# A change to a kernel

A Trainium2 kernel in Tile for eight cores. Each change is traced through the code before it is run; then its result is given, and at the end why.

## The inputs

From the reference program:

~~~python
kernel_name = 'mk_hybrid_d1_jaxref_r4_33d7ad'
~~~

The reference program's inputs, by name, type and shape, before any split over the cores:

~~~text
L0_attn_a_x: bfloat16 [8, 1024, 256]
L0_attn_a_wq: bfloat16 [256, 256]
L0_attn_a_bq: bfloat16 [256]
L0_attn_a_wk: bfloat16 [256, 256]
L0_attn_a_bk: bfloat16 [256]
L0_attn_a_wv: bfloat16 [256, 256]
L0_attn_a_bv: bfloat16 [256]
L0_attn_a_wo: bfloat16 [256, 256]
L0_attn_a_bo: bfloat16 [256]
L0_attn_a_w3d: bfloat16 [3, 256]
L0_attn_a_b3d: bfloat16 [3]
L0_attn_b_Wkqv: bfloat16 [16, 256, 48]
L0_attn_b_bkqv: bfloat16 [16, 48]
L0_ffn_W_r: bfloat16 [256, 256]
L0_ffn_W_k: bfloat16 [256, 256]
L0_ffn_W_v: bfloat16 [256, 256]
L0_ffn_mu_r: bfloat16 [256]
L0_ffn_mu_k: bfloat16 [256]
~~~

## The kernel

This version passes the check below.

~~~python
import concourse.bass as bass
import concourse.tile as tile
from concourse import mybir
F = mybir.ActivationFunctionType
A = mybir.AluOpType
AX = mybir.AxisListType
f32 = mybir.dt.float32
bf = mybir.dt.bfloat16
GROUPS = [list(range(8))]
EPS = 1e-5
def input_shard_spec():
    return {"L0_attn_a_x": (("core_a", "core_b", "hbm"), None, None)}
class K:
    def __init__(self, tc, ins, outs):
        self.tc, self.nc, self.ins, self.outs = tc, tc.nc, ins, outs
    def dep(self, later, earlier, why="order"):
        self.tc.add_manual_dep(
            later.ins, earlier.ins.name,
            mybir.DependencyInfo(mybir.DependencyClass.NoSync, mybir.DependencyReason.DATA),
            reason=why)
    def cp(self, eng, out, in_):
        return self.nc.scalar.copy(out, in_) if eng == "a" else self.nc.vector.tensor_copy(out, in_)
    def load(self):
        nc, c, ins = self.nc, self.c, self.ins
        x = ins["L0_attn_a_x"].rearrange("o (t p) d -> p (o t) d", p=128)
        self.x1 = c.tile([128, 8, 256], bf, name="x1")
        for b in range(4):
            nc.sync.dma_start(out=self.x1[:, 2 * b:2 * b + 2, :], in_=x[:, 2 * b:2 * b + 2, :])
        self.w3 = c.tile([3, 256], bf, name="w3")
        nc.scalar.dma_start(out=self.w3[:], in_=ins["L0_attn_a_w3d"][:, :])
        self.nat, self.cols = {}, {}
        def nat(n, key):
            t = c.tile([128, 2, 256], bf, name="nat_" + n)
            nc.scalar.dma_start(out=t[:], in_=ins[key].rearrange("(c p) d -> p c d", p=128))
            self.nat[n] = t
        def col(n, key):
            t = c.tile([128, 2], bf, name="col_" + n)
            nc.sync.dma_start(out=t[:], in_=ins[key].rearrange("(c p) -> p c", p=128))
            self.cols[n] = t
        nat("wo", "L0_attn_a_wo")
        nat("wv", "L0_attn_a_wv")
        col("bv", "L0_attn_a_bv")
        self.bo = c.tile([1, 256], bf, name="bo")
        nc.sync.dma_start(out=self.bo[:], in_=ins["L0_attn_a_bo"].rearrange("(o d) -> o d", o=1))
        col("muk", "L0_ffn_mu_k")
        col("mur", "L0_ffn_mu_r")
        nat("wk", "L0_ffn_W_k")
        nat("wr", "L0_ffn_W_r")
        nat("wz", "L0_ffn_W_v")
        self.bk = c.tile([1, 16, 48], bf, name="bk")
        nc.sync.dma_start(out=self.bk[:], in_=ins["L0_attn_b_bkqv"].rearrange("(o h) f -> o h f", o=1))
        self.wq_nat = c.tile([128, 2, 16, 48], bf, name="wq_nat")
        wsrc = ins["L0_attn_b_Wkqv"].rearrange("h (c p) f -> p c h f", p=128)
        for cc in range(2):
            nc.sync.dma_start(out=self.wq_nat[:, cc], in_=wsrc[:, cc])
    def consts(self):
        nc, c = self.nc, self.c
        nc.scalar.preload_act_table_set("sqrt_and_others")
        idt = c.tile([128, 128], bf, name="idt")
        nc.vector.memset(idt[:], 1.0)
        nc.gpsimd.affine_select(idt[:], idt[:], pattern=[[1, 128]], compare_op=A.is_equal, fill=0.0,
                                base=0, channel_multiplier=-1)
        self.idt = idt
        self.mhalf = c.tile([128, 8], f32, name="mhalf")
        nc.vector.memset(self.mhalf[:], -0.5)
        self.RQ = c.tile([128, 8, 18], bf, name="RQ")
        self.RK = c.tile([128, 8, 18], bf, name="RK")
        nc.vector.memset(self.RQ[:], 1.0)
        nc.vector.memset(self.RK[:], 1.0)
        self.Vp = c.tile([128, 8, 257], bf, name="Vp")
        nc.vector.memset(self.Vp[:, :, 256:257], 1.0)
    def consts_late(self):
        nc, c = self.nc, self.c
        self.e0 = c.tile([128, 128], bf, name="e0")
        nc.gpsimd.memset(self.e0[:], 0.0)
        nc.gpsimd.memset(self.e0[0:1, :], 1.0)
        self.xnT = []
        for l in range(2):
            t = c.tile([128, 2, 1026], bf, name=f"xnT_f{l}")
            nc.gpsimd.memset(t[:, :, 0:2], 0.0)
            self.xnT.append(t)
        self.V = c.tile([128, 8, 16, 17], bf, name="V")
        nc.gpsimd.memset(self.V[:, :, :, 16:17], 1.0)
    def transposed(self, name):
        nc = self.nc
        src = self.nat[name]
        p = self.pm.tile([128, 2, 256], bf, tag="m", name="wT_ps")
        for dc in range(2):
            for cc in range(2):
                nc.tensor.transpose(p[:, cc, dc * 128:dc * 128 + 128], src[:, dc, cc * 128:cc * 128 + 128], self.idt[:])
        return p
    def weights_a(self):
        nc, c = self.nc, self.c
        p = self.pm.tile([128, 2, 4], bf, tag="m", name="w3_ps")
        for cc in range(2):
            nc.tensor.transpose(p[:, cc, 0:3], self.w3[:, cc * 128:cc * 128 + 128], self.idt[0:3, 0:3])
        self.w3T = c.tile([128, 2, 3], bf, name="w3T")
        nc.vector.tensor_copy(self.w3T[:], p[:, :, 0:3])
    def weights_vo1(self):
        nc, c = self.nc, self.c
        p = self.transposed("wo")
        self.woT = c.tile([128, 2, 256], bf, name="woT")
        nc.scalar.copy(self.woT[:], p[:])
    def weights_vo2(self):
        nc, c = self.nc, self.c
        woT = self.woT
        p = self.pm.tile([128, 2, 256], f32, tag="m", name="wvo_ps")
        for cc in range(2):
            for ec in range(2):
                nc.tensor.matmul(p[:, cc, :], lhsT=self.nat["wv"][:, ec, cc * 128:cc * 128 + 128], rhs=woT[:, ec, :],
                                 start=ec == 0, stop=ec == 1)
        self.wvo = c.tile([128, 2, 256], bf, name="wvo")
        nc.scalar.copy(self.wvo[:], p[:])
        pb = self.pm.tile([1, 256], f32, tag="m", name="ba_ps")
        for ec in range(2):
            nc.tensor.matmul(pb[:], lhsT=self.cols["bv"][:, ec:ec + 1], rhs=woT[:, ec, :], start=ec == 0, stop=False)
        nc.tensor.matmul(pb[:], lhsT=self.idt[0:1, 0:1], rhs=self.bo[:], start=False, stop=True)
        self.ba = c.tile([128, 256], bf, name="ba")
        nc.gpsimd.memset(self.ba[:], 0.0)
        nc.scalar.copy(self.ba[0:1, :], pb[:])
    def weights_ffn1(self, k):
        nc, c = self.nc, self.c
        n, mu = (("wk", "muk"), ("wr", "mur"))[k]
        m32 = c.tile([128, 2, 2], f32, name="mu_" + n)
        nc.gpsimd.tensor_copy(m32[:, 0, :], self.cols[mu][:])
        nc.gpsimd.tensor_scalar(m32[:, 1, :], self.cols[mu][:], -1.0, 1.0, A.mult, A.add)
        p = self.transposed(n)
        w = c.tile([128, 2, 2, 256], bf, name="fw_" + n)
        for s in range(2):
            for cc in range(2):
                nc.scalar.activation(w[:, s, cc, :], p[:, cc, :], F.Copy, scale=m32[:, s, cc:cc + 1])
        self.fw[n] = w
    def weights_ffn2(self):
        nc, c = self.nc, self.c
        p = self.transposed("wz")
        w = c.tile([128, 2, 256], bf, name="fw_wz")
        nc.scalar.activation(w[:], p[:], F.Copy, scale=0.5)
        self.fw["wz"] = w
    def weights_qkv(self):
        nc, c = self.nc, self.c
        self.wv_ = c.tile([128, 3, 2, 256], bf, name="wkqv")
        for f in range(3):
            for cc in range(2):
                nc.gpsimd.tensor_copy(self.wv_[:, f, cc].rearrange("p (h f) -> p h f", f=16),
                                      self.wq_nat[:, cc, :, 16 * f:16 * f + 16])
        self.bV = c.tile([128, 256], bf, name="bV")
        nc.gpsimd.memset(self.bV[:], 0.0)
        nc.gpsimd.tensor_copy(self.bV[0:1].rearrange("p (h f) -> p h f", f=16), self.bk[:, :, 32:48])
        bq = c.tile([1, 256], bf, name="bq")
        nc.gpsimd.tensor_copy(bq[:].rearrange("p (h f) -> p h f", f=16), self.bk[:, :, 16:32])
        ind = c.tile([128, 8], bf, name="ind")
        nc.gpsimd.memset(ind[:], 0.25)
        nc.gpsimd.affine_select(ind[:], ind[:], pattern=[[-16, 8]], compare_op=A.is_ge, fill=0.0, base=0,
                                channel_multiplier=1)
        nc.gpsimd.affine_select(ind[:], ind[:], pattern=[[16, 8]], compare_op=A.is_ge, fill=0.0, base=15,
                                channel_multiplier=-1)
        self.mq = c.tile([128, 2], f32, name="mq")
        nc.vector.reduce_sum(self.mq[:], ind[:].rearrange("p (r e) -> p e r", e=2), axis=AX.X)
        pb = self.pm.tile([128, 2], f32, tag="m", name="bq_ps")
        for g in range(2):
            nc.tensor.matmul(pb[:, g:g + 1], lhsT=bq[:, 128 * g:128 * g + 128], rhs=self.e0[0:1, 0:1], start=True, stop=True)
        self.bQ = c.tile([128, 2, 2], f32, name="bQ")
        nc.vector.tensor_tensor(self.bQ[:], pb[:, :, None].broadcast_to([128, 2, 2]),
                                self.mq[:, None, :].broadcast_to([128, 2, 2]), A.mult)
    def stats(self, x, nt, tag=""):
        nc, w = self.nc, self.w
        st = w.tile([128, 2, 6], f32, tag="st" + tag, name="st")
        mv = w.tile([128, 2, 2], f32, tag="mv" + tag, name="mv")
        rs = w.tile([128, 2], f32, tag="rs" + tag, name="rs")
        ve = w.tile([128, 2], f32, tag="ve" + tag, name="ve")
        for t in range(nt):
            nc.vector.bn_stats(st[:, t, :], x[t])
        for t in range(nt):
            nc.vector.bn_aggr(mv[:, t, :], st[:, t, :])
        nc.vector.tensor_scalar(ve[:, 0:nt], mv[:, 0:nt, 1], EPS, None, A.add)
        nc.gpsimd.tensor_tensor(rs[:, 0:nt], ve[:, 0:nt], self.mhalf[:, 0:nt], A.pow)
        return mv, rs
    def normT(self, x, nt, dst, ms, evac="d", tag="m"):
        nc, w = self.nc, self.w
        mv, rs = ms
        p = self.pm.tile([128, 2, 256], bf, tag="m", name="lnT_ps")
        for t in range(nt):
            xn = w.tile([128, 256], bf, tag="xn", name="xn")
            nc.vector.tensor_scalar(xn[:], x[t], mv[:, t, 0:1], rs[:, t:t + 1], A.subtract, A.mult)
            for cc in range(2):
                nc.tensor.transpose(p[:, cc, t * 128:t * 128 + 128], xn[:, cc * 128:cc * 128 + 128], self.idt[:])
        self.cp(evac, dst, p[:, :, 0:nt * 128])
    def ln(self, x, nt, dst, evac="d"):
        self.normT(x, nt, dst, self.stats(x, nt), evac)
    def pos(self):
        nc, w = self.nc, self.w
        nt = 8
        p = self.pm.tile([128, nt, 3], f32, tag="m", name="pos_ps")
        for t in range(nt):
            for cc in range(2):
                a = 128 * t
                nc.tensor.matmul(p[:, t, :], lhsT=self.aT[:, cc, a:a + 128], rhs=self.w3T[:, cc], start=cc == 0, stop=cc == 1)
        Q, R = self.RQ, self.RK
        Qv = Q[:, :, 0:12].rearrange("p t (a b j) -> p t a b j", a=2, b=2)
        Rv = R[:, :, 0:12].rearrange("p t (a b j) -> p t b a j", a=2, b=2)
        pb = p[:, :, None, :].broadcast_to([128, nt, 2, 3])
        pt = w.tile([128, nt, 3], f32, tag="ptl", name="ptl")
        pq = w.tile([128, nt, 3], f32, tag="pq", name="pq")
        sv = w.tile([128, nt, 1], f32, tag="sv", name="sv")
        sr = w.tile([128, nt, 1], f32, tag="sr", name="sr")
        nc.vector.tensor_copy(Qv[:, :, 0], pb)
        nc.vector.tensor_tensor(Qv[:, :, 1], pb, Qv[:, :, 0], A.subtract)
        nc.vector.tensor_tensor(pt[:], Qv[:, :, 0, 0], Qv[:, :, 1, 0], A.add)
        nc.vector.tensor_scalar(Rv[:, :, 0], Qv[:, :, 0], -2.0, None, A.mult)
        nc.vector.tensor_tensor(pq[:], pt[:], pt[:], A.mult)
        nc.vector.tensor_scalar(Rv[:, :, 1], Qv[:, :, 1], -2.0, None, A.mult)
        nc.vector.reduce_sum(sv[:], pq[:], axis=AX.X)
        nc.vector.tensor_copy(Q[:, :, 12:13], sv[:])
        nc.vector.tensor_tensor(sr[:], sv[:], Q[:, :, 12:13], A.subtract)
        nc.vector.tensor_copy(Q[:, :, 13:14], sr[:])
        nc.vector.tensor_tensor(Q[:, :, 14:15], sr[:], Q[:, :, 13:14], A.subtract)
        nc.vector.tensor_copy(R[:, :, 15:18], Q[:, :, 12:15])
    def posT(self, b):
        nc = self.nc
        ps = self.pm.tile([18, 2, 256], bf, tag="m", name="posT_ps")
        for t in range(2):
            i = 2 * b + t
            nc.tensor.transpose(ps[:, 0, 128 * t:128 * t + 128], self.RQ[:, i], self.idt[:])
            nc.tensor.transpose(ps[:, 1, 128 * t:128 * t + 128], self.RK[:, i], self.idt[:])
        self.cp("d" if b % 2 == 0 else "a", self.RT[:, :, 256 * b:256 * b + 256], ps[:])
    def g_vproj(self, b, e):
        nc = self.nc
        p = self.pm.tile([128, 2, 256], f32, tag="m", name="vp_ps")
        for t in range(2):
            for cc in range(2):
                nc.tensor.matmul(p[:, t, :], lhsT=self.aT[:, cc, 256 * b + 128 * t:256 * b + 128 * t + 128],
                                 rhs=self.wvo[:, cc, :], start=cc == 0, stop=False)
            nc.tensor.matmul(p[:, t, :], lhsT=self.e0[:], rhs=self.ba[:], start=False, stop=True)
            yield 768, 0
        self.cp(e, self.Vp[:, 2 * b:2 * b + 2, 0:256], p[:])
    def dist(self, b):
        nc, w = self.nc, self.w
        n = 512 * b + 384
        d = self.c.tile([128, n], f32, name=f"dist{b}")
        out = []
        blocks = [(j, 256 * b, 256, 256 * j) for j in range(2 * b + 1)] + [(2 * b + 1, 256 * b + 128, 128, 256 * (2 * b + 1))]
        for lo in range(0, n, 1024):
            hi = min(n, lo + 1024)
            s = self.ps.tile([128, 1024], f32, tag="s", name="sq_ps")
            for (j, q0, nq, off) in blocks:
                if lo <= off < hi:
                    nc.tensor.matmul(s[:, off - lo:off - lo + nq], lhsT=self.RT[:, 1, 128 * j:128 * j + 128],
                                     rhs=self.RT[:, 0, q0:q0 + nq], start=True, stop=True)
            nc.vector.tensor_scalar(d[:, lo:hi], s[:, 0:hi - lo], 0.0, None, A.max)
            out.append(nc.scalar.activation(d[:, lo:hi], d[:, lo:hi], F.Sqrt))
        self.d[b] = d
        return out
    def expa(self, b):
        nc = self.nc
        n = 512 * b + 384
        P = self.c.tile([128, n], bf, name=f"Pa{b}")
        out = [nc.scalar.activation(P[:], self.d[b][:], F.Exp, scale=-0.25)]
        for t in range(2):
            off = 256 * (2 * b) if t == 0 else 256 * (2 * b + 1)
            nc.gpsimd.affine_select(P[:, off:off + 128], P[:, off:off + 128], pattern=[[1, 128]], compare_op=A.is_ge,
                                    fill=0.0, base=0, channel_multiplier=-1)
        self.Pa[b] = P
        return out
    def g_ava(self, b):
        nc, w = self.nc, self.w
        P = self.Pa[b]
        mvs = self.lnbufs(2)
        for t in range(2):
            i = 2 * b + t
            o = self.pm.tile([128, 257], f32, tag="m", name="oa_ps")
            for j in range(i + 1):
                off = 256 * j + 128 * t if j <= 2 * b else 256 * j
                nc.tensor.matmul(o[:], lhsT=P[:, off:off + 128], rhs=self.Vp[:, j, :], start=j == 0, stop=j == i)
                if j % 3 == 2 and j < i:
                    yield 768, 0
            yield 257 * (i % 3 + 1), 0
            rd = w.tile([128, 1], f32, tag="rd", name="rd")
            nc.vector.reciprocal(rd[:], o[:, 256:257])
            nc.vector.scalar_tensor_tensor(self.x2[:, i, :], o[:, 0:256], rd[:], self.x1[:, i, :], A.mult, A.add)
    def lnbufs(self, nt):
        return None
    def g_ln(self, x, nt, dst, e):
        ms = self.stats(x, nt)
        yield 0, 2600 if nt == 2 else 1900
        nc, w = self.nc, self.w
        mv, rs = ms
        p = self.pm.tile([128, 2, 256], bf, tag="m", name="lnT_ps")
        xns = []
        for t in range(nt):
            xn = w.tile([128, 256], bf, tag="xn", name="xn")
            nc.vector.tensor_scalar(xn[:], x[t], mv[:, t, 0:1], rs[:, t:t + 1], A.subtract, A.mult)
            xns.append(xn)
        yield 0, 300
        for t in range(nt):
            for cc in range(2):
                nc.tensor.transpose(p[:, cc, t * 128:t * 128 + 128], xns[t][:, cc * 128:cc * 128 + 128], self.idt[:])
        yield 256 * nt, 0
        self.cp(e, dst, p[:, :, 0:nt * 128])
        yield 0, 700
    def g_ffn(self, l, xin, xout, i0, nt, e):
        nc, w = self.nc, self.w
        T = self.xnT[l]
        n = nt * 128
        t0 = 2 + 128 * i0
        yield from self.g_ln([xin[:, i0 + t, :] for t in range(nt)], nt, T[:, :, t0:t0 + n], e)
        pk = self.pm.tile([128, 2, 256], f32, tag="m", name="k_ps")
        q = 0
        for m in range(2):
            for s in range(2):
                for cc in range(2):
                    nc.tensor.matmul(pk[:, m, 0:n], lhsT=self.fw["wk"][:, s, cc, 128 * m:128 * m + 128],
                                     rhs=T[:, cc, t0 - s:t0 - s + n], start=(s == 0 and cc == 0), stop=(s == 1 and cc == 1))
                    q += n
                    if q >= 768:
                        yield q, 0
                        q = 0
        kr = w.tile([128, 2, n], bf, tag="kr", name="kr")
        if e == "a":
            nc.scalar.activation(kr[:], pk[:, :, 0:n], F.Relu)
        else:
            nc.vector.tensor_scalar(kr[:], pk[:, :, 0:n], 0.0, None, A.max)
        k2 = w.tile([128, 2, n], bf, tag="k2", name="k2")
        nc.vector.tensor_tensor(k2[:], kr[:], kr[:], A.mult)
        pr = self.pm.tile([128, 2, 256], f32, tag="m", name="r_ps")
        for t in range(nt):
            for s in range(2):
                for cc in range(2):
                    a = t0 - s + 128 * t
                    nc.tensor.matmul(pr[:, t, :], lhsT=T[:, cc, a:a + 128], rhs=self.fw["wr"][:, s, cc, :],
                                     start=(s == 0 and cc == 0), stop=(s == 1 and cc == 1))
                    q += 256
                    if q >= 768:
                        yield q, 0
                        q = 0
        if q:
            yield q, 0
        th = w.tile([128, nt, 256], bf, tag="th", name="th")
        act = nc.scalar.activation(th[:], pr[:, 0:nt, :], F.Tanh, scale=0.5)
        if l == 0:
            self.later.append(act)
        pv = self.pm.tile([128, 2, 256], f32, tag="m", name="v_ps")
        for t in range(nt):
            for m in range(2):
                nc.tensor.matmul(pv[:, t, :], lhsT=k2[:, m, 128 * t:128 * t + 128], rhs=self.fw["wz"][:, m, :],
                                 start=m == 0, stop=m == 1)
            yield 512, 0
        u = w.tile([128, nt, 256], bf, tag="u", name="u")
        nc.vector.scalar_tensor_tensor(u[:], th[:], 1.0, pv[:, 0:nt, :], A.add, A.mult)
        nc.vector.tensor_tensor(xout, u[:], xin[:, i0:i0 + nt, :], A.add)
    def g_qkv(self, b, e):
        nc = self.nc
        sl = slice(256 * b, 256 * b + 256)
        yield from self.g_ln([self.x3[:, 2 * b + t, :] for t in range(2)], 2, self.bT[:, :, sl], e)
        wk, wq, wv = self.wv_[:, 0], self.wv_[:, 1], self.wv_[:, 2]
        pq = self.pm.tile([128, 2, 256], f32, tag="m", name="qq_ps")
        for g in range(2):
            for cc in range(2):
                nc.tensor.matmul(pq[:, g, :], lhsT=wq[:, cc, 128 * g:128 * g + 128], rhs=self.bT[:, cc, sl],
                                 start=cc == 0, stop=cc == 1)
            yield 512, 0
        for g in range(2):
            for h in range(2):
                if e == "a" and g == 1:
                    nc.scalar.activation(self.QT[:, g, h, sl], pq[:, g, :], F.Identity, bias=self.bQ[:, g, h:h + 1],
                                         scale=self.mq[:, h:h + 1])
                else:
                    nc.vector.tensor_scalar(self.QT[:, g, h, sl], pq[:, g, :], self.mq[:, h:h + 1], self.bQ[:, g, h:h + 1],
                                            A.mult, A.add)
        pk = self.pm.tile([128, 2, 256], f32, tag="m", name="kk_ps")
        for g in range(2):
            for cc in range(2):
                nc.tensor.matmul(pk[:, g, :], lhsT=wk[:, cc, 128 * g:128 * g + 128], rhs=self.bT[:, cc, sl],
                                 start=cc == 0, stop=cc == 1)
            yield 512, 0
        self.cp(e, self.KT[:, :, sl], pk[:])
        p = self.pm.tile([128, 2, 256], f32, tag="m", name="vv_ps")
        for t in range(2):
            for cc in range(2):
                a = 256 * b + 128 * t
                nc.tensor.matmul(p[:, t, :], lhsT=self.bT[:, cc, a:a + 128], rhs=wv[:, cc, :], start=cc == 0, stop=False)
            nc.tensor.matmul(p[:, t, :], lhsT=self.e0[:], rhs=self.bV[:], start=False, stop=True)
            yield 768, 0
        self.cp(e, self.V[:, 2 * b:2 * b + 2, :, 0:16], p[:].rearrange("p t (h f) -> p t h f", f=16))
        yield 0, 600
    def g_layer1(self, b, e):
        yield from self.g_vproj(b, e)
        self.later.extend(self.expa(b))
        yield 0, 1200 + 400 * b
        yield from self.g_ava(b)
        yield from self.g_ffn(0, self.x2, self.x3[:, 2 * b:2 * b + 2, :], 2 * b, 2, e)
        yield from self.g_qkv(b, e)
        self.done.add(b)
    def steps(self):
        out = []
        for i in range(8):
            for P in range(2):
                for jj in range(i + 1):
                    out.append((i, i if jj == 0 else jj - 1, P))
        return out
    def score(self, st):
        i, j, P = st
        qs, ks = slice(128 * i, 128 * i + 128), slice(128 * j, 128 * j + 128)
        s = self.ps.tile([128, 2, 2, 256], f32, tag="s", name="s_ps")
        for g in range(2):
            for r in range(2):
                rg = 2 * P + r
                rows = slice(32 * rg, 32 * rg + 32)
                self.nc.tensor.matmul(s[:, r, g, :], lhsT=self.KT[rows, g, ks], rhs=self.QT[rows, g, :, qs],
                                      start=True, stop=True, tile_position=(32 * rg, 0))
        return s
    def expb(self, st, s):
        i, j, P = st
        nc = self.nc
        p = self.pp.tile([128, 8, 128], bf, tag="p", name="p")
        nc.scalar.activation(p[:].rearrange("p h q -> p (h q)"), s[:].rearrange("p r g n -> p (r g n)"), F.Exp)
        if j == i:
            nc.gpsimd.affine_select(p[:], p[:], pattern=[[0, 8], [1, 128]], compare_op=A.is_ge, fill=0.0, base=0,
                                    channel_multiplier=-1)
        return p
    def avb(self, st, p):
        i, j, P = st
        nc, w = self.nc, self.w
        if self.avcnt.get(i, 0) == 0:
            self.av = self.pa.tile([128, 16, 17], f32, tag="av", name="av")
        n = self.avcnt.get(i, 0)
        self.avcnt[i] = n + 1
        total = 2 * (i + 1)
        av = self.av
        for r in range(2):
            for g in range(2):
                for e in range(2):
                    h = 8 * g + 2 * (2 * P + r) + e
                    q = 4 * r + 2 * g + e
                    nc.tensor.matmul(av[:, h, :], lhsT=p[:, q, :], rhs=self.V[:, j, h, :],
                                     start=n == 0 and q == 0, stop=n == total - 1 and q == 7, skip_group_check=True)
        if n == total - 1:
            rd = w.tile([128, 16], f32, tag="rdb", name="rdb")
            nc.vector.reciprocal(rd[:], av[:, :, 16])
            o = w.tile([128, 256], bf, tag="ob", name="ob")
            nc.vector.tensor_tensor(o[:].rearrange("p (h f) -> p h f", f=16), av[:, :, 0:16],
                                    rd[:, :, None].broadcast_to([128, 16, 16]), A.mult)
            nc.vector.tensor_tensor(self.x4[:, i, :], o[:], self.x3[:, i, :], A.add)
            self.tiles_done.add(i)
    def g_out(self, cc, k, i0, nt):
        yield from self.g_ffn(1, self.x4, self.x5[k][:], i0, nt, "d")
        self.gather(cc, k, i0, nt)
    def dummy(self, n):
        if self.fill is None:
            self.fill = self.pa.tile([128, 512], f32, tag="av", name="fill")
        for _ in range(n):
            self.nc.tensor.matmul(self.fill[:], lhsT=self.idt[:], rhs=self.x1[:, 0:2, :], start=True, stop=True)
    def main(self, cc):
        self.done, self.tiles_done, self.avcnt, self.fill = set(), set(), {}, None
        steps = self.steps()
        RATE = 0.52
        pe = act = 0.0
        work = [[self.g_layer1(b, "a" if b < 2 else "d"), 0.0, b] for b in range(4)]
        outs = list(enumerate(self.chunks))
        pend = []
        free = [0.0, 0.0]
        nexts = 0
        while work or nexts < len(steps) or pend or outs:
            while outs and all(t in self.tiles_done for t in range(outs[0][1][0], sum(outs[0][1]))):
                k, (i0, nt) = outs.pop(0)
                work.append([self.g_out(cc, k, i0, nt), pe + 1000, 10 + k])
            cand = []
            if nexts < len(steps) and steps[nexts][0] // 2 in self.done:
                cand.append((free[0], 0, None))
            if pend:
                cand.append((min(x[0] for x in pend), 1, None))
            for it in work[:2 if nexts == 0 else 3]:
                cand.append((it[1], 2 + it[2], it))
            ready = [x for x in cand if x[0] <= pe]
            if not ready:
                t = min(x[0] for x in cand)
                if nexts == 0 and t - pe > 450:
                    self.dummy(1)
                    pe += 266 if pe > 3400 else 430
                else:
                    pe = t
                continue
            _, kind, it = min(ready, key=lambda x: x[1])
            if kind == 0:
                st = steps[nexts]
                nexts += 1
                sc = self.score(st)
                pe += 370
                act = max(act, pe + 150) + 904
                free = [free[1], act + 120]
                p = self.expb(st, sc)
                pend.append([act + (1300 if st[0] == st[1] else 120), st, p])
            elif kind == 1:
                x = min(pend, key=lambda x: x[0])
                pend.remove(x)
                self.avb(x[1], x[2])
                pe += 220
            else:
                try:
                    cols, wait = next(it[0])
                    pe += cols * RATE
                    it[1] = pe + wait
                except StopIteration:
                    work.remove(it)
    def gather(self, cc, idx, i0, nt):
        nc = self.nc
        recv = cc.sems[idx]
        ev = self.every[idx]
        x5 = self.x5[idx]
        inc = cc.remote_dma_broadcast_einops(ev[:], x5[:].rearrange("p t d -> p (t d)"), remote_sem=recv,
                                             repeat="R p f -> S p R f")
        cc.wait_inc(recv, inc, acquire=[ev[:]])
        o = self.outs[0].rearrange("b (t p) d -> p b t d", p=128)
        for t in range(nt):
            nc.sync.dma_start(out=o[:, :, i0 + t, :], in_=ev[:, :, 256 * t:256 * t + 256])
    def run(self):
        tc, nc = self.tc, self.nc
        with tc.tile_pool(name="c", bufs=1) as self.c, tc.tile_pool(name="w", bufs=3) as self.w, \
                tc.tile_pool(name="pp", bufs=4) as self.pp, \
                tc.tile_pool(name="ps", bufs=2, space=bass.MemoryType.PSUM) as self.ps, \
                tc.tile_pool(name="pa", bufs=1, space=bass.MemoryType.PSUM) as self.pa, \
                tc.tile_pool(name="pm", bufs=3, space=bass.MemoryType.PSUM) as self.pm:
            c = self.c
            self.load()
            self.consts()
            self.aT = c.tile([128, 2, 1024], bf, name="aT")
            self.bT = c.tile([128, 2, 1024], bf, name="bT")
            self.RT = c.tile([18, 2, 1024], bf, name="RT")
            self.x2 = c.tile([128, 8, 256], bf, name="x2")
            self.x3 = c.tile([128, 8, 256], bf, name="x3")
            self.x4 = c.tile([128, 8, 256], bf, name="x4")
            self.KT = c.tile([128, 2, 1024], bf, name="KT")
            self.QT = c.tile([128, 2, 2, 1024], bf, name="QT")
            self.d, self.Pa, self.fw = {}, {}, {}
            self.chunks = chunks = [(0, 2), (2, 2), (4, 2), (6, 1), (7, 1)]
            self.x5 = [c.tile([128, nt, 256], bf, name=f"x5_{k}") for k, (_, nt) in enumerate(chunks)]
            self.every = [c.tile([128, 8, nt * 256], bf, name=f"every{k}") for k, (_, nt) in enumerate(chunks)]
            sqs = []
            xs = [[self.x1[:, 2 * b + t, :] for t in range(2)] for b in range(4)]
            aTs = [self.aT[:, :, 256 * b:256 * b + 256] for b in range(4)]
            with tc.manual_schedule():
                self.weights_a()
                ms = [self.stats(xs[b], 2, tag="a") for b in range(2)]
                self.weights_vo1()
                self.normT(xs[0], 2, aTs[0], ms[0], "a")
                ms.append(self.stats(xs[2], 2, tag="a"))
                self.weights_vo2()
                self.normT(xs[1], 2, aTs[1], ms[1], "a")
                ms.append(self.stats(xs[3], 2, tag="a"))
                self.consts_late()
                self.normT(xs[2], 2, aTs[2], ms[2], "a")
                self.weights_ffn1(0)
                self.normT(xs[3], 2, aTs[3], ms[3], "d")
                self.pos()
                self.weights_ffn1(1)
                self.weights_ffn2()
                for b in range(4):
                    self.posT(b)
                for b in range(4):
                    sqs += self.dist(b)
                    if b == 1:
                        self.weights_qkv()
            self.later = []
            E = mybir.EngineType
            with tc.collective(replica_groups=GROUPS, shared_outs=[e[:] for e in self.every], sems=len(chunks)) as cc:
                with tc.manual_schedule(engines={E.PE, E.Activation}):
                    self.main(cc)
                for t in self.later:
                    for q in sqs:
                        self.dep(t, q)
def kernel(tc, ins, outs):
    K(tc, ins, outs).run()
~~~

## The check

Each version is built for the chip and then run in the instruction-level simulator with its race detector on. The run must end, and the outputs must be finite and agree with the reference within bounds. A version can fail by a data race, a semaphore race, a deadlock, NaN or inf, wrong values, a read of memory that it has not written, or a refusal by the build. The simulator fills memory that was never written with NaN and refuses most reads of bytes that still belong to an earlier tile. Tile gives a tile its slot at its first write; tiles of one tag take their slots in the order in which the code first writes them, while other ready work may be reordered; a deadlock over slots is found when the kernel is built.

## Change 1, to the kernel above

~~~diff
--- before.py
+++ after.py
@@ -233,6 +233,7 @@
             nc.tensor.matmul(p[:, t, :], lhsT=self.e0[:], rhs=self.ba[:], start=False, stop=True)
             yield 768, 0
         self.cp(e, self.Vp[:, 2 * b:2 * b + 2, 0:256], p[:])
+        self.E(e, 598, 478)
     def dist(self, b):
         nc, w = self.nc, self.w
         n = 512 * b + 384
@@ -264,7 +265,6 @@
     def g_ava(self, b):
         nc, w = self.nc, self.w
         P = self.Pa[b]
-        mvs = self.lnbufs(2)
         for t in range(2):
             i = 2 * b + t
             o = self.pm.tile([128, 257], f32, tag="m", name="oa_ps")
@@ -277,11 +277,18 @@
             rd = w.tile([128, 1], f32, tag="rd", name="rd")
             nc.vector.reciprocal(rd[:], o[:, 256:257])
             nc.vector.scalar_tensor_tensor(self.x2[:, i, :], o[:, 0:256], rd[:], self.x1[:, i, :], A.mult, A.add)
-    def lnbufs(self, nt):
-        return None
+            self.D(620)
+    def D(self, ns, after=0.0):
+        self.tD = max(self.tD, self.pe + 100, after) + ns + 50
+        return self.tD
+    def C(self, ns, after=0.0):
+        self.tA = max(self.tA, self.pe + 120, after) + ns
+        return self.tA
+    def E(self, eng, d, a):
+        return (self.C(a) if eng == "a" else self.D(d)) + 120
     def g_ln(self, x, nt, dst, e):
         ms = self.stats(x, nt)
-        yield 0, 2600 if nt == 2 else 1900
+        yield 0, self.D(480 * nt + 200) + 600 + 160 * nt
         nc, w = self.nc, self.w
         mv, rs = ms
         p = self.pm.tile([128, 2, 256], bf, tag="m", name="lnT_ps")
@@ -290,13 +297,13 @@
             xn = w.tile([128, 256], bf, tag="xn", name="xn")
             nc.vector.tensor_scalar(xn[:], x[t], mv[:, t, 0:1], rs[:, t:t + 1], A.subtract, A.mult)
             xns.append(xn)
-        yield 0, 300
+        yield 0, self.D(256 * nt) + 100
         for t in range(nt):
             for cc in range(2):
                 nc.tensor.transpose(p[:, cc, t * 128:t * 128 + 128], xns[t][:, cc * 128:cc * 128 + 128], self.idt[:])
         yield 256 * nt, 0
         self.cp(e, dst, p[:, :, 0:nt * 128])
-        yield 0, 700
+        yield 0, self.E(e, 198 + 66 * nt, 478)
     def g_ffn(self, l, xin, xout, i0, nt, e):
         nc, w = self.nc, self.w
         T = self.xnT[l]
@@ -321,6 +328,7 @@
             nc.vector.tensor_scalar(kr[:], pk[:, :, 0:n], 0.0, None, A.max)
         k2 = w.tile([128, 2, n], bf, tag="k2", name="k2")
         nc.vector.tensor_tensor(k2[:], kr[:], kr[:], A.mult)
+        rk = self.D(335, self.E(e, 598, 478)) + 100
         pr = self.pm.tile([128, 2, 256], f32, tag="m", name="r_ps")
         for t in range(nt):
             for s in range(2):
@@ -332,12 +340,13 @@
                     if q >= 768:
                         yield q, 0
                         q = 0
-        if q:
-            yield q, 0
+        yield q, 0
         th = w.tile([128, nt, 256], bf, tag="th", name="th")
         act = nc.scalar.activation(th[:], pr[:, 0:nt, :], F.Tanh, scale=0.5)
         if l == 0:
             self.later.append(act)
+        rt = self.C(478)
+        yield 0, rk
         pv = self.pm.tile([128, 2, 256], f32, tag="m", name="v_ps")
         for t in range(nt):
             for m in range(2):
@@ -347,6 +356,7 @@
         u = w.tile([128, nt, 256], bf, tag="u", name="u")
         nc.vector.scalar_tensor_tensor(u[:], th[:], 1.0, pv[:, 0:nt, :], A.add, A.mult)
         nc.vector.tensor_tensor(xout, u[:], xin[:, i0:i0 + nt, :], A.add)
+        self.D(300 * nt + 168 * nt + 100, rt + 100)
     def g_qkv(self, b, e):
         nc = self.nc
         sl = slice(256 * b, 256 * b + 256)
@@ -366,6 +376,9 @@
                 else:
                     nc.vector.tensor_scalar(self.QT[:, g, h, sl], pq[:, g, :], self.mq[:, h:h + 1], self.bQ[:, g, h:h + 1],
                                             A.mult, A.add)
+        rq = self.D(1808 if e == "d" else 904)
+        if e == "a":
+            rq = max(rq, self.C(902))
         pk = self.pm.tile([128, 2, 256], f32, tag="m", name="kk_ps")
         for g in range(2):
             for cc in range(2):
@@ -373,6 +386,7 @@
                                  start=cc == 0, stop=cc == 1)
             yield 512, 0
         self.cp(e, self.KT[:, :, sl], pk[:])
+        rq = max(rq, self.E(e, 598, 478))
         p = self.pm.tile([128, 2, 256], f32, tag="m", name="vv_ps")
         for t in range(2):
             for cc in range(2):
@@ -381,11 +395,11 @@
             nc.tensor.matmul(p[:, t, :], lhsT=self.e0[:], rhs=self.bV[:], start=False, stop=True)
             yield 768, 0
         self.cp(e, self.V[:, 2 * b:2 * b + 2, :, 0:16], p[:].rearrange("p t (h f) -> p t h f", f=16))
-        yield 0, 600
+        yield 0, max(rq, self.E(e, 598, 478)) + 100
     def g_layer1(self, b, e):
         yield from self.g_vproj(b, e)
         self.later.extend(self.expa(b))
-        yield 0, 1200 + 400 * b
+        yield 0, self.C(430 * (b + 1)) + 850
         yield from self.g_ava(b)
         yield from self.g_ffn(0, self.x2, self.x3[:, 2 * b:2 * b + 2, :], 2 * b, 2, e)
         yield from self.g_qkv(b, e)
@@ -440,29 +454,37 @@
             nc.vector.tensor_tensor(o[:].rearrange("p (h f) -> p h f", f=16), av[:, :, 0:16],
                                     rd[:, :, None].broadcast_to([128, 16, 16]), A.mult)
             nc.vector.tensor_tensor(self.x4[:, i, :], o[:], self.x3[:, i, :], A.add)
+            self.D(1000)
             self.tiles_done.add(i)
     def g_out(self, cc, k, i0, nt):
         yield from self.g_ffn(1, self.x4, self.x5[k][:], i0, nt, "d")
         self.gather(cc, k, i0, nt)
-    def dummy(self, n):
+    def run_pe(self, cols, count, ns=0.0):
+        t0 = self.pe
+        self.hist = [x for x in self.hist if x[0] > t0 - 3413]
+        warm = sum(x[1] for x in self.hist) >= 3100
+        self.pe += cols * (0.52 if warm else 0.84) + ns * (0.62 if warm else 1.0)
+        self.hist.append((self.pe, count))
+    def dummy(self):
         if self.fill is None:
-            self.fill = self.pa.tile([128, 512], f32, tag="av", name="fill")
-        for _ in range(n):
-            self.nc.tensor.matmul(self.fill[:], lhsT=self.idt[:], rhs=self.x1[:, 0:2, :], start=True, stop=True)
+            self.fill = self.pd.tile([128, 256], f32, tag="av", name="fill")
+        self.nc.tensor.matmul(self.fill[:], lhsT=self.idt[:], rhs=self.x1[:, 0, :], start=True, stop=True)
+        self.run_pe(256, 256)
     def main(self, cc):
         self.done, self.tiles_done, self.avcnt, self.fill = set(), set(), {}, None
         steps = self.steps()
-        RATE = 0.52
-        pe = act = 0.0
+        self.pe = self.tA = self.tD = 0.0
+        self.hist = []
         work = [[self.g_layer1(b, "a" if b < 2 else "d"), 0.0, b] for b in range(4)]
         outs = list(enumerate(self.chunks))
         pend = []
         free = [0.0, 0.0]
         nexts = 0
+        self.log = []
         while work or nexts < len(steps) or pend or outs:
             while outs and all(t in self.tiles_done for t in range(outs[0][1][0], sum(outs[0][1]))):
                 k, (i0, nt) = outs.pop(0)
-                work.append([self.g_out(cc, k, i0, nt), pe + 1000, 10 + k])
+                work.append([self.g_out(cc, k, i0, nt), self.pe, 10 + k])
             cand = []
             if nexts < len(steps) and steps[nexts][0] // 2 in self.done:
                 cand.append((free[0], 0, None))
@@ -470,37 +492,39 @@
                 cand.append((min(x[0] for x in pend), 1, None))
             for it in work[:2 if nexts == 0 else 3]:
                 cand.append((it[1], 2 + it[2], it))
-            ready = [x for x in cand if x[0] <= pe]
+            ready = [x for x in cand if x[0] <= self.pe]
             if not ready:
                 t = min(x[0] for x in cand)
-                if nexts == 0 and t - pe > 450:
-                    self.dummy(1)
-                    pe += 266 if pe > 3400 else 430
+                self.hist = [x for x in self.hist if x[0] > self.pe - 3413]
+                if t - self.pe > 120 and sum(x[1] for x in self.hist) < 3900 and (work or nexts < len(steps) - 4):
+                    self.dummy()
                 else:
-                    pe = t
+                    self.pe = t
                 continue
             _, kind, it = min(ready, key=lambda x: x[1])
             if kind == 0:
                 st = steps[nexts]
                 nexts += 1
                 sc = self.score(st)
-                pe += 370
-                act = max(act, pe + 150) + 904
-                free = [free[1], act + 120]
+                self.run_pe(0, 256, 535)
+                self.tA = max(self.tA, self.pe + 150) + 904
+                free = [free[1], self.tA + 120]
                 p = self.expb(st, sc)
-                pend.append([act + (1300 if st[0] == st[1] else 120), st, p])
+                pend.append([self.tA + (1300 if st[0] == st[1] else 120), st, p])
             elif kind == 1:
                 x = min(pend, key=lambda x: x[0])
                 pend.remove(x)
                 self.avb(x[1], x[2])
-                pe += 220
+                self.run_pe(0, 136, 312)
             else:
                 try:
-                    cols, wait = next(it[0])
-                    pe += cols * RATE
-                    it[1] = pe + wait
+                    cols, after = next(it[0])
+                    if cols:
+                        self.run_pe(cols, cols)
+                    it[1] = after
                 except StopIteration:
                     work.remove(it)
+        print("model end", self.pe)
     def gather(self, cc, idx, i0, nt):
         nc = self.nc
         recv = cc.sems[idx]
@@ -519,6 +543,7 @@
                 tc.tile_pool(name="ps", bufs=2, space=bass.MemoryType.PSUM) as self.ps, \
                 tc.tile_pool(name="pa", bufs=1, space=bass.MemoryType.PSUM) as self.pa, \
                 tc.tile_pool(name="pm", bufs=3, space=bass.MemoryType.PSUM) as self.pm:
+            self.pd = self.pa
             c = self.c
             self.load()
             self.consts()
~~~

### Trace

1. Hunks in order.
   - g_vproj, g_ava, g_ln, g_ffn, g_qkv, g_layer1 and avb gain calls to `self.D`, `self.C` and `self.E`. These are Python clocks `tD` and `tA`, and they touch no buffer.
   - The no-op `lnbufs` goes.
   - The second yielded value becomes an absolute time instead of a delay.
   - `yield q, 0` becomes unconditional.
   - `run_pe` replaces RATE.
   - `dummy` writes `fill` [128, 256] f32 from `self.pd`, tag "av", reading `x1[:, 0, :]`.
   - main's dummy condition loses `nexts == 0`, and its costs go through `run_pe`.
   - A print is added.
   - run sets `self.pd = self.pa`.

2. New names. Are `self.pe`, `tA`, `tD` and `hist` set before they are read? The generators are lazy, and main assigns `self.pe = self.tA = self.tD = 0.0` and `self.hist = []` before the first `next`. `self.stats` and `self.normT`, called earlier in run, use none of them. The local `E = mybir.EngineType` does not hide the method `self.E`, and `self.d` differs from `self.D`. `self.pd` is set before main. Closed.

3. Yield protocol. `it[1] = after` with 0 means ready at once, as the previous `pe + 0` did. `yield q, 0` with q = 0 skips run_pe. Can main's loop run for ever? With nothing ready, either a dummy advances pe by at least 133 or pe jumps to t, so it terminates.

4. Data flow through the reordered generators. `g_layer1(b)` reads `xnT` columns t0 - 1, written by block b - 1. Do the lower blocks still trace first? The choice is `min(ready, key=lambda x: x[1])`, so ready lower blocks win, but a waiting block 0 lets block 1 advance. At the first wait block 0 is ready at 3168 and block 1 at 4888 (step 6), and blocks draw on shared monotone clocks, so block 0 normally keeps its lead. No overtaking is shown by the printed numbers, but the whole schedule was not run by hand.

5. Operands of the dummy. lhsT is idt [128, 128] bf16, rhs is [128, 256] bf16, and the output is 256 fp32 = 1024 bytes, inside one 2 KiB bank, as the Trainium skill's PSUM page requires of one matmul. Pools: ps is 2 × 2 banks, pa 1, pm 3, which makes 8. Legal, and no space is added.

6. When is the first dummy traced?
   - Layer 0 runs vproj: 768 columns cold is 645 ns, twice, so pe = 1290. Then E gives tA = 1410 + 478 = 1888, and `self.C(430 * (b + 1)) + 850` gives 2318 + 850 = 3168.
   - Layer 1 runs vproj: pe = 1935, then 2580. tA = 2700 + 478 = 3178, then 4038, so it is ready at 4888.
   - At pe = 2580 nothing is ready. t - pe = 588 > 120, and hist holds 4 × 768 = 3072 < 3900, so dummy() runs. `self.fill` is None, so the tile is created and first written here, with nexts = 0.
   - The next dummies are at 2795 and 2928. At 3061 the gap of 107 stops them.
   - Thus fill takes the single slot of tag "av" in pa before any `av` tile exists.

7. Are dummies still confined to the time before the scores? The old condition was `if nexts == 0 and t - pe > 450`. The new one is `if t - self.pe > 120 and sum(x[1] for x in self.hist) < 3900 and (work or nexts < len(steps) - 4)`. It has no bound on av use.

8. Middle trip. A cold score plus avb costs 535 + 312 = 847 of ACT's 904 period, a gap of only 57, so a purely cold score stream need not call dummy. A warm one costs 332 + 193 = 525 and leaves about 379, with only about 1480 counts per 3413 ns window from the steps themselves. Dummies are therefore probable there but depend on the layer work. The last trip needs its own check.

9. Last trip. There are 72 steps. After the last avb of i = 7, tile 7 enters tiles_done and g_out for chunk 4 (tile 7) is appended to work.
   - `yield 0, self.D(480 * nt + 200) + 600 + 160 * nt` with nt = 1 comes after `self.D(1000)`. So the wait is at least 100 + 1000 + 50 + 680 + 50 + 760, over 2600 ns.
   - By then nexts = 72 and pend is empty. At most the rest of chunk 3's output also has work, and it is small: 128 token columns.
   - The recent history is mostly steps of 256 and 136 counts, below 3900. `work` is non-empty, so the condition holds and dummy() runs. The following wait `self.D(256 * nt) + 100` offers another gap.
   - These dummies write the same `self.fill`, since it is no longer None and is never reset.

10. What does that do to the slot? avb creates `self.av = self.pa.tile([128, 16, 17], f32, tag="av", name="av")` for i = 0..7, in the pool opened with `bufs=1`. Because `self.pd = self.pa` and the tag is also "av", fill and every av share one slot. A tile's release depends on all its accessors. The accessors of fill include the dummies of step 6 and those of step 9.
    - av(0)'s first matmul needs the slot, so it needs the last dummy to be done.
    - That dummy stands after av(0) through av(7) in the PE stream.
    - main is traced inside `tc.manual_schedule(engines={E.PE, E.Activation})`, so PE keeps the written order and cannot pull the late dummy forward. The Trainium skill's TensorE page likewise gives MATMULs program order, with only LDWEIGHTS pulled ahead.
    - The result is a cycle: av(0) waits for fill's release, the release waits for the last dummy, and the last dummy waits in PE order behind av(0).

11. Could the version before the change have held the same cycle? There, dummies required nexts == 0, so all came before the first score and hence before av(0). fill was released first, and no cycle arose. The removed guard was what closed it.

12. Could this instead end as a race or stale read? Tile gives av no address until fill is released, so no overlapping write is emitted. The stall comes first, while the slots are assigned.

13. Weighing. The model clocks, operands and bank count close. The ordering question of step 4 would matter only in a kernel that gets built. The fill tile, living from before av(0) to after av(7) in a one-slot tag with PE order fixed, is a certain cycle. The forecast is a slot deadlock found when the kernel is built.

Verdict before the run: it deadlocks (chance of passing: 3 in 100).

### Result

The version deadlocked.

~~~text
concourse.bass_interp.DeadlockException: Deadlock detected!
Tile av_728 (needed by I-729, InstMatmult from kernel.py::448) is waiting for a slot of tag 'av' (without tag= or offset=, a tile's tag is its name) of pool 'pa' (bufs=1); all of that tag's slots are held by fill_474.
If the tiles on a line above must be live at the same time, raise bufs= for their tag or give some of them another tag.
Core 0, ins I-730, InstMatmult from kernel.py::448 deadlocked waiting for instruction I-729, InstMatmult from kernel.py::448 to start in instruction I-730
Core 0, ins I-731, InstMatmult from kernel.py::448 deadlocked waiting for instruction I-730, InstMatmult from kernel.py::448 to start in instruction I-731
Core 0, ins I-733, InstMatmult from kernel.py::448 deadlocked waiting for instruction I-729, InstMatmult from kernels/tile_own_7
~~~

## Trying a fix

Step 10 found this cycle: `fill_474` is the pre-score dummy tile holding the one `av` slot of `pa` (bufs=1), and `av_728`, wanted by matmul I-729 in `avb`, needs its release. I-730 and I-731 only queue behind I-729. The message is cut after I-733.

~~~diff
--- before.py
+++ after.py
@@ -467,6 +467,5 @@
         self.hist.append((self.pe, count))
     def dummy(self):
-        if self.fill is None:
-            self.fill = self.pd.tile([128, 256], f32, tag="av", name="fill")
+        self.fill = self.pd.tile([128, 256], f32, tag="m", name="fill")
         self.nc.tensor.matmul(self.fill[:], lhsT=self.idt[:], rhs=self.x1[:, 0, :], start=True, stop=True)
         self.run_pe(256, 256)
@@ -544,5 +543,5 @@
                 tc.tile_pool(name="pa", bufs=1, space=bass.MemoryType.PSUM) as self.pa, \
                 tc.tile_pool(name="pm", bufs=3, space=bass.MemoryType.PSUM) as self.pm:
-            self.pd = self.pa
+            self.pd = self.pm
             c = self.c
             self.load()
~~~

Each dummy now has its own `m` tile, free after one matmul, so `av` stands alone in `pa`; PSUM stays at 8 banks. A dummy comes only when none of the generators that main looks at is ready, and there no `m` tile that is already written has untraced uses, so three slots suffice. The remaining risk is a hidden one: two generators' `xn` pairs need four tiles of three buffers, should the new clocks reverse their transposes. Chance of passing: 84 in 100.

The patched version passed the check.

The patched version passed the check but was not run on a chip. The patch cures the fault: the late dummies stay, and none of them writes a tile that `av` waits for. The `xn` risk did not show. The patch gives the dummies no space of their own, so a dummy may now wait for an `m` slot that layer work still holds. Before the first score, the two slots of tag "s" in `ps` would also serve.

## Why change 1 failed

A slot is released only after every access to its tile, so in a one-slot tag each tile's last access must be able to run before the next tile's first write. Slot allocation and the PE order fixed by `tc.manual_schedule` give that rule here. Before the change, `nexts == 0` protected these lines: the last write of fill was traced before any score, and so before any `avb`.

On a chip. The build stops while the instructions are being ordered, so no program exists and nothing reaches a chip.

The trace in hindsight. The forecast was right. Steps 6, 9 and 10 decided it.

Step 9 counts from too early a moment at "over 2600 ns". The sum is 2640 from the pe of the last avb, but the generator first runs after that avb's own 312 or 193 ns. The remaining wait is about 2330 to 2450 where the generator runs next and `tD` was not already ahead, still far above 120.

Step 4 left the block order open. The patched version keeps the same modelled clocks and choices, and so the same order, and it passed the check. Which late dummy came first is not shown by the message.

To carry over. When a loosened guard lets a long-lived tile be accessed later, check that its last access can still run before the first write of the next tile of the same one-slot tag. An engine whose order is fixed cannot pull that access forward.
